# A change to a kernel

A Trainium2 kernel in raw Bass for eight cores. Each change is traced through the code before it is run; then its result is given, and at the end why.

## The inputs

From the reference program:

~~~python
kernel_name = 'mk_sandwich_d1_jaxref_4096_a152df'
def setup_inputs(seed: int = 0):
    np.random.seed(seed)
    _w = jnp.asarray
    def _L0_attn_setup():
        import jax, jax.numpy as jnp
        import numpy as np
        BH = 32
        BW = 32
        key = jax.random.key(seed)
        k1, k2, k3, k4 = jax.random.split(key, 4)
        B, S, K, N = (2, 2048, 4096, 4096)
        data = jax.random.normal(k1, (B, S, K), dtype=jnp.float32)
        weight = jax.random.normal(k2, (N, K), dtype=jnp.float32) * 0.02
        bias = jax.random.normal(k3, (N,), dtype=jnp.float32) * 0.02
        Nb, Kb = (N // BH, K // BW)
        block_on = jax.random.uniform(k4, (Nb, Kb)) < 0.3
        mask = jnp.repeat(jnp.repeat(block_on, BH, axis=0), BW, axis=1).astype(jnp.int32)
        return {'data': data, 'mask': mask, 'weight': weight, 'bias': bias}
    _L0_attn_in = _L0_attn_setup()
    def _L0_ffn_setup():
        import jax, jax.numpy as jnp
        import numpy as np
        NUM_EXPERTS = 4
        HIDDEN = 4096
        RANK = 8
        ALPHA = 8.0
        SCALE = ALPHA / RANK
        key = jax.random.key(seed)
        ks = jax.random.split(key, 6)
        B, T, H, E, R = (4, 4096, HIDDEN, NUM_EXPERTS, RANK)
        x = jax.random.normal(ks[0], (B, T, H), dtype=jnp.float32)
        W_up = jax.random.normal(ks[1], (H, H), dtype=jnp.float32) / np.sqrt(H)
        gate_w = jax.random.normal(ks[2], (E, H), dtype=jnp.float32) / np.sqrt(H)
        expert_bias = jnp.zeros((E,), dtype=jnp.float32)
        lora_A = jax.random.normal(ks[3], (E, R, H), dtype=jnp.float32) / np.sqrt(H)
        lora_B = jax.random.normal(ks[4], (E, H, R), dtype=jnp.float32) * 0.01
        return {'x': x, 'W_up': W_up, 'gate_w': gate_w, 'expert_bias': expert_bias, 'lora_A': lora_A, 'lora_B': lora_B}
    _L0_ffn_in = _L0_ffn_setup()
    _d = {
        "L0_attn_data": _L0_attn_in["data"],
        "L0_attn_mask": _L0_attn_in["mask"],
        "L0_attn_weight": _L0_attn_in["weight"],
        "L0_attn_bias": _L0_attn_in["bias"],
        "L0_ffn_W_up": _L0_ffn_in["W_up"],
        "L0_ffn_gate_w": _L0_ffn_in["gate_w"],
        "L0_ffn_expert_bias": _L0_ffn_in["expert_bias"],
        "L0_ffn_lora_A": _L0_ffn_in["lora_A"],
        "L0_ffn_lora_B": _L0_ffn_in["lora_B"],
    }
    _x0 = _d["L0_attn_data"]
    _d["L0_attn_data"] = jax.random.normal(jax.random.fold_in(jax.random.key(seed), 1), (1, 8192, 4096), dtype=_x0.dtype)
    del _x0
    return _d
~~~

## The kernel

This version passes the check below.

~~~python
import numpy as np
import ml_dtypes
from contextlib import ExitStack
import concourse.bass as bass
import concourse.mybir as mybir
from concourse.bass_utils import run_bass_kernel_spmd
F32 = mybir.dt.float32
BF16 = mybir.dt.bfloat16
I32 = mybir.dt.int32
AF = mybir.ActivationFunctionType
ALU = mybir.AluOpType
AX = mybir.AxisListType
D = 4096
T = 1024
TC = 8
KC = 32
JN = 16
NS = 256
HALF = 2048
NCORES = 8
CK = 8
CW = CK * NS
NCH = JN * KC // CK
RING = 12
FIRST = [(0, 0), (1, 0), (0, 1), (1, 1), (2, 0), (2, 1)] + [(j, i) for i in range(2, 5) for j in range(3)] + \
    [(0, 5), (1, 5), (0, 6), (2, 5), (1, 6), (0, 7), (2, 6), (1, 7), (2, 7)]
LAST = [(13, 0), (14, 0), (13, 1), (14, 1), (15, 0), (15, 1)] + [(j, i) for i in range(2, 8) for j in (13, 14, 15)]
ATTN = [(j, i) for j in range(JN) for i in range(TC)]
FFN = FIRST + [(j, i) for j in range(3, 13) for i in range(TC)] + LAST
NB = len(ATTN)
POS = {(3, j, i): s for s, (j, i) in enumerate(ATTN)}
POS.update({(5, j, i): NB + s for s, (j, i) in enumerate(FFN)})
TILE_END = [max(POS[3 if t < JN else 5, t % JN, i] for i in range(TC)) + 1 for t in range(2 * JN)]
TILE_HEAD = [min(POS[3 if t < JN else 5, t % JN, i] for i in range(TC)) for t in range(2 * JN)]
ROW_END = [max(POS[5, j, i] for j in range(JN)) for i in range(TC)]
TR_A = [5, 7, 10, 13, 16, 19, 21, 24]
TR_B = [6, 8, 11, 14, 17, 20, 22, 25]
SQ_A = [0, 0, 0, 9, 12, 15, 18, 21]
SQ_B = [0, 0, 0, 10, 13, 16, 19, 22]
GATE = [7, 9, 12, 15, 18, 21, 23, 26]
def build_program():
    nc = bass.Bass("TRN2", target_bir_lowering=False, dynamic_dma_scratch_size=4096)
    i_x = nc.dram_tensor("x", [T, D], F32, kind="ExternalInput").ap()
    i_mw = nc.dram_tensor("mw", [NCH, 128, CW], I32, kind="ExternalInput").ap()
    i_bw = nc.dram_tensor("bw", [NCH, 128, CW], F32, kind="ExternalInput").ap()
    i_bu = nc.dram_tensor("bu", [NCH, 128, CW], F32, kind="ExternalInput").ap()
    i_ag = nc.dram_tensor("agh", [128, 32 * 36], F32, kind="ExternalInput").ap()
    i_bb = nc.dram_tensor("bb", [32, D], F32, kind="ExternalInput").ap()
    i_bias = nc.dram_tensor("bias", [1, D], F32, kind="ExternalInput").ap()
    i_eb = nc.dram_tensor("ebias", [1, 4], F32, kind="ExternalInput").ap()
    i_id = nc.dram_tensor("ident", [128, 128], BF16, kind="ExternalInput").ap()
    i_g = nc.dram_tensor("gmat", [128, 128], BF16, kind="ExternalInput").ap()
    i_tw = nc.dram_tensor("tiew", [1, 4], F32, kind="ExternalInput").ap()
    d_xmid = nc.dram_tensor("xmid", [T, D], F32, kind="Internal").ap()
    o_y = nc.dram_tensor("y", [T, D], F32, kind="ExternalOutput").ap()
    with ExitStack() as st:
        sb = lambda n, s, d: st.enter_context(nc.sbuf_tensor(n, s, d))
        psum = lambda n, s, d: st.enter_context(nc.psum_tensor(n, s, d))
        sem = lambda n: st.enter_context(nc.semaphore(n))
        fm = sb("fm", [128, KC * 1024], BF16)
        mo = sb("mo", [128, TC * 4096], BF16)
        wr = sb("wr", [128, RING * CW], BF16)
        stage = sb("stage", [128, 4 * CW], F32)
        agb = sb("agb", [128, 32 * 36], BF16)
        zfm = sb("zfm", [128, T], BF16)
        biasb = sb("biasb", [128, 2 * NS], BF16)
        bbj = sb("bbj", [128, 3 * NS], BF16)
        identb = sb("identb", [128, 128], BF16)
        gmatb = sb("gmatb", [128, 128], BF16)
        psj = sb("psj", [128, 4 * 64], BF16)
        bm = sb("bm", [128, 4 * 64], BF16)
        acc = sb("acc", [128, 2 * 128], F32)
        junk = sb("junk", [128, NS], BF16)
        bnst = sb("bnst", [128, 8 * 6], F32)
        bnmv = sb("bnmv", [128, 2 * 4], F32)
        rq1 = sb("rq1", [128, 2 * 4], F32)
        st2 = sb("st2", [128, 6 * 8], F32)
        st3 = sb("st3", [128, 8 * 6], F32)
        st4 = sb("st4", [128, 8 * 7], F32)
        hs3 = sb("hs3", [128, 8 * 4], F32)
        lg = sb("lg", [128, 4], F32)
        lgm = sb("lgm", [128, 2], F32)
        ohm = sb("ohm", [128, 8], F32)
        zpb = sb("zpb", [128, 32], BF16)
        ebias_b = sb("ebias_b", [128, 4], F32)
        tiew_b = sb("tiew_b", [128, 4], F32)
        epsv = sb("epsv", [128, 1], F32)
        pm = [psum("pm%d" % b, [128, 512], F32) for b in range(4)]
        pt = [psum("pt%d" % b, [128, 1024], BF16) for b in range(2)]
        pk = [psum("pk%d" % b, [128, 512], F32) for b in range(2)]
        d_const = [sem("d_const%d" % n) for n in range(2)]
        d_eb = [sem("d_eb%d" % n) for n in range(2)]
        d_ag = sem("d_ag")
        d_bias = [sem("d_bias%d" % n) for n in range(2)]
        d_bb = [sem("d_bb%d" % n) for n in range(3)]
        d_x = [sem("d_x%d" % n) for n in range(8)]
        d_mask = [sem("d_mask%d" % n) for n in range(4)]
        d_w = [sem("d_w%d" % n) for n in range(RING)]
        d_xr = [sem("d_xr%d" % n) for n in range(4)]
        d_xm = [sem("d_xm%d" % n) for n in range(4)]
        d_xf = [sem("d_xf%d" % n) for n in range(4)]
        d_y = [sem("d_y%d" % n) for n in range(4)]
        v_k = sem("v_k")
        v_bn = sem("v_bn")
        v_r1 = sem("v_r1")
        v_seg = sem("v_seg")
        v_bm = sem("v_bm")
        v_wm = sem("v_wm")
        v_ev = sem("v_ev")
        v_s2 = sem("v_s2")
        v_s3 = sem("v_s3")
        v_s4 = sem("v_s4")
        v_res = sem("v_res")
        v_n3 = sem("v_n3")
        v_gate = sem("v_gate")
        v_zt = sem("v_zt")
        v_y = sem("v_y")
        a_sd1 = sem("a_sd1")
        a_n1 = sem("a_n1")
        a_tev = sem("a_tev")
        a_q = sem("a_q")
        a_sd2 = sem("a_sd2")
        a_sd3 = sem("a_sd3")
        a_sd4 = sem("a_sd4")
        a_sq3 = sem("a_sq3")
        a_ev = sem("a_ev")
        a_xc = sem("a_xc")
        t_tr = sem("t_tr")
        t_g = sem("t_g")
        t_mm = sem("t_mm")
        t_z = sem("t_z")
        t_zt = sem("t_zt")
        mof = mo[:, :].bitcast(F32)
        stagei = stage[:, :].bitcast(I32)
        fm_v = fm[:, :].rearrange("p (kc t) -> p kc t", t=1024)
        xin = lambda c: mof[:, (c % 4) * 4096:(c % 4 + 1) * 4096]
        xh1 = lambda c: wr[:, (8 + 2 * (c % 2)) * CW:(10 + 2 * (c % 2)) * CW]
        slot = lambda q: wr[:, (q % RING) * CW:(q % RING + 1) * CW]
        mslot = lambda q: stagei[:, (q % 4) * CW:(q % 4 + 1) * CW]
        xhalf = lambda i, h: stage[:, (i % 2) * 4096 + h * HALF:(i % 2) * 4096 + (h + 1) * HALF]
        mohalf = lambda i, h: mo[:, i * 4096 + h * HALF:i * 4096 + (h + 1) * HALF]
        moblk = lambda j, i: mo[:, i * 4096 + j * NS:i * 4096 + (j + 1) * NS]
        accs = lambda j, i: acc[:, i * 16 + j:i * 16 + j + 1]
        accq = lambda j, i: acc[:, 128 + i * 16 + j:128 + i * 16 + j + 1]
        acc_v = acc[:, :].rearrange("p (s i j) -> p s i j", s=2, j=16)
        SUM, SQ, VAR, SD, R, C = range(6)
        s2 = lambda f, i, n: st2[:, f * 8 + i:f * 8 + i + n]
        s3 = lambda f, i: st3[:, i * 6 + f:i * 6 + f + 1]
        s4 = lambda f, i: st4[:, i * 7 + f:i * 7 + f + 1]
        LN2_SET = [(0, 1), (1, 1), (2, 1), (3, 5)]
        w_cnt = lambda q: 16 * (q // RING + 1)
        def sync_prog(e):
            e.dma_start(out=identb[:, :], in_=i_id[:, :]).then_inc(d_const[0], 16)
            def load_x(c):
                for h in range(2):
                    if c >= 4:
                        e.wait_ge(a_n1, c - 3)
                    e.dma_start(out=xin(c)[:, h * HALF:(h + 1) * HALF],
                                in_=i_x[c * 128:(c + 1) * 128, h * HALF:(h + 1) * HALF]
                                ).then_inc(d_x[(c % 4) * 2 + h], 16)
            def load_mask(q):
                if q >= 4:
                    e.wait_ge(v_seg, q - 3)
                e.dma_start(out=mslot(q), in_=i_mw[q, :, :]).then_inc(d_mask[q % 4], 16)
            for c in range(4):
                load_x(c)
            e.dma_start(out=gmatb[:, :], in_=i_g[:, :]).then_inc(d_const[1], 16)
            for c in range(4, 8):
                load_mask(c - 4)
                load_x(c)
            for q in range(4, NCH):
                load_mask(q)
            for i in range(TC):
                for h in range(2):
                    s = (i % 2) * 2 + h
                    if i < 2:
                        e.wait_ge(v_seg, NCH - 3 + s)
                    else:
                        e.wait_ge(v_n3, 2 * (i - 2) + h + 1)
                        e.wait_ge(a_sq3, 2 * (i - 2) + h + 1)
                        e.wait_ge(d_xm[s], 16 * (i // 2))
                    e.dma_start(out=xhalf(i, h),
                                in_=i_x[i * 128:(i + 1) * 128, h * HALF:(h + 1) * HALF]).then_inc(d_xr[s], 16)
            def load_xmid(i):
                for h in range(2):
                    s = (i % 2) * 2 + h
                    e.wait_ge(d_xm[s], 16 * (i // 2 + 1))
                    if i < 2:
                        e.wait_ge(v_n3, 2 * (i + 6) + h + 1)
                        e.wait_ge(a_sq3, 2 * (i + 6) + h + 1)
                        e.wait_ge(d_xm[s], 16 * 4)
                    else:
                        e.wait_ge(d_y[s], 16 * (i // 2))
                    e.dma_start(out=xhalf(i, h),
                                in_=d_xmid[i * 128:(i + 1) * 128, h * HALF:(h + 1) * HALF]).then_inc(d_xf[s], 16)
            load_xmid(0)
            load_xmid(1)
            for i in range(TC):
                for h in range(2):
                    e.wait_ge(v_y, 2 * i + h + 1)
                    e.dma_start(out=o_y[i * 128:(i + 1) * 128, h * HALF:(h + 1) * HALF],
                                in_=xhalf(i, h)).then_inc(d_y[(i % 2) * 2 + h], 16)
                if i + 2 < TC:
                    load_xmid(i + 2)
            for s in range(4):
                e.wait_ge(d_y[s], 16 * 4)
                e.wait_ge(d_xm[s], 16 * 4)
        def gpsimd_prog(e):
            def load_w(t, c):
                q = 4 * t + c
                src = i_bw if t < JN else i_bu
                if t >= 3:
                    e.wait_ge(t_mm, TILE_END[t - 3])
                e.dma_start(out=slot(q), in_=src[q % NCH, :, :]).then_inc(d_w[q % RING], 16)
            def load_bias(j):
                if j >= 2:
                    e.wait_ge(v_ev, TILE_END[j - 2])
                e.dma_start(out=biasb[:, (j % 2) * NS:(j % 2 + 1) * NS],
                            in_=i_bias[0:1, j * NS:(j + 1) * NS].broadcast_to([128, NS])
                            ).then_inc(d_bias[j % 2], 16)
            def load_bb(j):
                if j >= 3:
                    e.wait_ge(t_mm, TILE_END[JN + j - 3])
                e.dma_start(out=bbj[0:32, (j % 3) * NS:(j % 3 + 1) * NS],
                            in_=i_bb[:, j * NS:(j + 1) * NS]).then_inc(d_bb[j % 3], 16)
            load_bias(0)
            load_bias(1)
            for c in range(4):
                e.wait_ge(d_x[((c + 3) % 4) * 2 + 1], 16 * ((c + 3) // 4 + 1))
                load_w(0, c)
            e.dma_start(out=agb[:, :], in_=i_ag[:, :]).then_inc(d_ag, 16)
            e.wait_ge(d_x[7], 32)
            for c in range(4):
                load_w(1, c)
            for c in range(4):
                e.wait_ge(t_tr, 4 * 7 if c < 2 else 4 * 8)
                load_w(2, c)
            e.wait_ge(v_k, 4)
            for j in range(3):
                load_bb(j)
            for t in range(3, 2 * JN):
                for c in range(4):
                    load_w(t, c)
                if 2 <= t - 1 < JN:
                    load_bias(t - 1)
                if t - JN >= 3:
                    load_bb(t - JN)
        def tensor_prog(e):
            def transposes(n, src, groups):
                for g in groups:
                    seq = 4 * n + g
                    if seq >= 2:
                        e.wait_ge(a_tev, seq - 1)
                    for u in range(8):
                        kc = g * 8 + u
                        ins = e.transpose(pt[g % 2][:, u * 128:(u + 1) * 128],
                                          src[:, kc * 128:(kc + 1) * 128], identb[:, :])
                    ins.then_inc(t_tr, 1)
            def mask_groups(q):
                e.wait_ge(v_seg, q + 1)
                if q >= 2:
                    e.wait_ge(v_bm, q - 1)
                e.matmul(pk[q % 2][:, 0:64], gmatb[:, :], psj[:, (q % 4) * 64:(q % 4 + 1) * 64],
                         start=True, stop=True).then_inc(t_g, 1)
            def acc_chunk(bank, t, i, c, stop):
                for u in range(CK):
                    k = c * CK + u
                    ins = e.matmul(bank[:, 0:NS], fm[:, k * 1024 + i * 128:k * 1024 + (i + 1) * 128],
                                   slot(4 * t + c)[:, u * NS:(u + 1) * NS],
                                   start=(k == 0), stop=(stop and k == KC - 1))
                return ins
            def bank_free(s):
                if s >= 4:
                    if s - 4 < NB:
                        e.wait_ge(v_ev, s - 3)
                    else:
                        e.wait_ge(a_ev, 2 * (s - 4 - NB) + 2)
            def attn_block(j, i):
                s = POS[3, j, i]
                bank_free(s)
                for c in range(4):
                    if s == TILE_HEAD[j]:
                        e.wait_ge(v_wm, 4 * j + c + 1)
                    ins = acc_chunk(pm[s % 4], j, i, c, True)
                ins.then_inc(t_mm, 1)
            def gates(i):
                e.wait_ge(a_tev, 32 + 4 * i + 4)
                if i >= 2:
                    e.wait_ge(v_zt, i - 1)
                for k in range(KC):
                    ins = e.matmul(pk[i % 2][:, 0:36], fm[:, k * 1024 + i * 128:k * 1024 + (i + 1) * 128],
                                   agb[:, k * 36:(k + 1) * 36], start=(k == 0), stop=(k == KC - 1))
                ins.then_inc(t_z, 1)
            def z_transpose(i):
                e.wait_ge(v_gate, 6 * i + 6)
                e.transpose(pk[i % 2][:, :].bitcast(BF16)[0:32, 512:640], zpb[:, :], identb[:, :]).then_inc(t_zt, 1)
            def ffn_block(j, i):
                s = POS[5, j, i]
                t = JN + j
                bank_free(s)
                for c in range(4):
                    if s == TILE_HEAD[t]:
                        e.wait_ge(d_w[(4 * t + c) % RING], w_cnt(4 * t + c))
                    acc_chunk(pm[s % 4], t, i, c, False)
                    if j == 0 and c == 1:
                        z_transpose(i)
                if j == 0:
                    e.wait_ge(v_zt, i + 1)
                if s == TILE_HEAD[t]:
                    e.wait_ge(d_bb[j % 3], 16 * (j // 3 + 1))
                e.matmul(pm[s % 4][:, 0:NS], zfm[:, i * 128:(i + 1) * 128],
                         bbj[:, (j % 3) * NS:(j % 3 + 1) * NS], start=False, stop=True).then_inc(t_mm, 1)
            e.wait_ge(d_const[0], 16)
            for c in range(5):
                e.wait_ge(a_n1, c + 1)
                transposes(c, xh1(c), range(4))
            e.wait_ge(d_const[1], 16)
            mask_groups(0)
            e.wait_ge(a_n1, 6)
            transposes(5, xh1(5), range(4))
            mask_groups(1)
            e.wait_ge(a_n1, 7)
            transposes(6, xh1(6), range(4))
            e.wait_ge(a_tev, 16)
            for c in range(4):
                if c == 1:
                    mask_groups(2)
                    e.wait_ge(a_n1, 8)
                    transposes(7, xh1(7), range(4))
                if c == 2:
                    mask_groups(3)
                e.wait_ge(v_wm, c + 1)
                for i in range(4):
                    ins = acc_chunk(pm[i], 0, i, c, True)
                    if c == 3:
                        ins.then_inc(t_mm, 1)
            mask_groups(4)
            e.wait_ge(a_tev, 32)
            for j in range(JN):
                for i in range(TC):
                    if j == 0 and i < 4:
                        continue
                    attn_block(j, i)
                    if j == 0 and i < 7:
                        mask_groups(i + 1)
                    elif i % 2 == 0 and j + 1 < JN:
                        mask_groups(4 * (j + 1) + i // 2)
                    if j == JN - 1:
                        for r in range(TC):
                            mid_tensor(e, r, i, transposes, gates)
            for n, (j, i) in enumerate(FFN):
                ffn_block(j, i)
                for r in range(TC):
                    mid_tensor(e, r, 8 + n, transposes, gates)
        def mid_tensor(e, r, p, transposes, gates):
            if p == TR_A[r]:
                e.wait_ge(v_n3, 2 * r + 1)
                transposes(TC + r, mo[:, r * 4096:(r + 1) * 4096], (0, 1))
            if p == TR_B[r]:
                e.wait_ge(v_n3, 2 * r + 2)
                transposes(TC + r, mo[:, r * 4096:(r + 1) * 4096], (2, 3))
            if p == GATE[r]:
                if r == 0:
                    e.wait_ge(d_ag, 16)
                    e.wait_ge(v_bm, NCH)
                gates(r)
        def vector_prog(e):
            def ln1(c):
                for h in range(2):
                    e.wait_ge(d_x[(c % 4) * 2 + h], 16 * (c // 4 + 1))
                    for u in range(4):
                        n = 4 * h + u
                        e.bn_stats(bnst[:, 6 * n:6 * n + 6], xin(c)[:, n * 512:(n + 1) * 512]).then_inc(v_bn, 1)
                b = c % 4
                e.wait_ge(v_bn, 9 * c + 8)
                e.bn_aggr(bnmv[:, 2 * b:2 * b + 2], bnst[:, :]).then_inc(v_bn, 1)
                e.wait_ge(a_sd1, c + 1)
                e.reciprocal(rq1[:, 2 * b:2 * b + 1], bnmv[:, 2 * b + 1:2 * b + 2]).then_inc(v_r1, 1)
                e.wait_ge(v_r1, 2 * c + 1)
                e.scalar_tensor_tensor(rq1[:, 2 * b + 1:2 * b + 2], in0=bnmv[:, 2 * b:2 * b + 1], scalar=-1.0,
                                       in1=rq1[:, 2 * b:2 * b + 1], op0=ALU.mult, op1=ALU.mult).then_inc(v_r1, 1)
            def mask_sum(q):
                e.wait_ge(d_mask[q % 4], 16 * (q // 4 + 1))
                if q >= 4:
                    e.wait_ge(t_g, q - 3)
                with nc.allow_low_precision(reason="a block sum of mask ints is compared with zero"):
                    e.tensor_reduce(out=psj[:, (q % 4) * 64:(q % 4 + 1) * 64],
                                    in_=mslot(q).rearrange("p (g w) -> p g w", w=32),
                                    axis=AX.X, op=ALU.add).then_inc(v_seg, 1)
            def mask_apply(q):
                b = bm[:, (q % 4) * 64:(q % 4 + 1) * 64]
                e.wait_ge(t_g, q + 1)
                if q >= 4:
                    e.wait_ge(v_wm, q - 3)
                e.tensor_single_scalar(out=b, in_=pk[q % 2][:, 0:64], scalar=0.0, op=ALU.is_gt).then_inc(v_bm, 1)
                e.wait_ge(d_w[q % RING], w_cnt(q))
                e.wait_ge(v_bm, q + 1)
                ap = slot(q).rearrange("p (g w) -> p g w", w=32)
                e.tensor_tensor(out=ap, in0=ap, in1=b.unsqueeze(2).broadcast_to([128, 64, 32]),
                                op=ALU.mult).then_inc(v_wm, 1)
            def evict(j, i):
                s = POS[3, j, i]
                if i == 0:
                    e.wait_ge(d_bias[j % 2], 16 * (j // 2 + 1))
                e.wait_ge(t_mm, s + 1)
                e.scalar_tensor_tensor(out=moblk(j, i), in0=pm[s % 4][:, 0:NS], scalar=1.0,
                                       in1=biasb[:, (j % 2) * NS:(j % 2 + 1) * NS],
                                       op0=ALU.mult, op1=ALU.add, accum_out=accs(j, i)).then_inc(v_ev, 1)
            def ln2(g):
                i, n = LN2_SET[g]
                e.wait_ge(v_ev, POS[3, JN - 1, i + n - 1] + 1)
                e.wait_ge(a_q, POS[3, JN - 1, i + n - 1] + 1)
                e.reduce_sum(st2[:, 0:16].rearrange("p (f i) -> p f i", i=8)[:, :, i:i + n],
                             acc_v[:, :, i:i + n, :], axis=AX.X).then_inc(v_s2, 1)
                e.wait_ge(v_s2, 4 * g + 1)
                e.tensor_mul(s2(VAR, i, n), s2(SUM, i, n), s2(SUM, i, n)).then_inc(v_s2, 1)
                e.wait_ge(v_s2, 4 * g + 2)
                e.scalar_tensor_tensor(s2(VAR, i, n), in0=s2(SQ, i, n), scalar=float(D), in1=s2(VAR, i, n),
                                       op0=ALU.mult, op1=ALU.subtract).then_inc(v_s2, 1)
            def ln2_r(g):
                i, n = LN2_SET[g]
                e.wait_ge(a_sd2, g + 1)
                e.reciprocal(s2(R, i, n), s2(SD, i, n)).then_inc(v_s2, 1)
            def residual(i, h):
                n = (i % 2) * 2 + h
                e.wait_ge(d_xr[n], 16 * (i // 2 + 1))
                e.wait_ge(v_s2, 4 * min(i, 3) + 4)
                e.scalar_tensor_tensor(out=xhalf(i, h), in0=mohalf(i, h), scalar=s2(R, i, 1),
                                       in1=xhalf(i, h), op0=ALU.mult, op1=ALU.add,
                                       accum_out=hs3[:, 4 * i + h:4 * i + h + 1]).then_inc(v_res, 1)
            def ln3(i):
                e.wait_ge(v_res, 2 * i + 2)
                e.wait_ge(a_sq3, 2 * i + 2)
                e.reduce_sum(st3[:, i * 6:i * 6 + 2], hs3[:, 4 * i:4 * i + 4].rearrange("p (f h) -> p f h", h=2),
                             axis=AX.X).then_inc(v_s3, 1)
                e.wait_ge(v_s3, 5 * i + 1)
                e.tensor_mul(s3(VAR, i), s3(SUM, i), s3(SUM, i)).then_inc(v_s3, 1)
                e.wait_ge(v_s3, 5 * i + 2)
                e.scalar_tensor_tensor(s3(VAR, i), in0=s3(SQ, i), scalar=float(D), in1=s3(VAR, i),
                                       op0=ALU.mult, op1=ALU.subtract).then_inc(v_s3, 1)
                e.tensor_scalar(s3(C, i), s3(SUM, i), 1.0 / D, None, ALU.mult).then_inc(v_s3, 1)
            def ln3_r(i):
                e.wait_ge(a_sd3, i + 1)
                e.reciprocal(s3(R, i), s3(SD, i)).then_inc(v_s3, 1)
            def apply3(i):
                e.wait_ge(v_s3, 5 * i + 5)
                for h in range(2):
                    e.tensor_scalar(out=mohalf(i, h), in0=xhalf(i, h), scalar1=s3(C, i),
                                    scalar2=s3(R, i), op0=ALU.subtract,
                                    op1=ALU.mult).then_inc(v_n3, 1)
            def gate(i):
                b = 6 * i
                z = pk[i % 2]
                e.wait_ge(t_z, i + 1)
                e.tensor_add(lg[:, :], z[:, 32:36], ebias_b[:, :]).then_inc(v_gate, 1)
                e.wait_ge(v_gate, b + 1)
                e.reduce_max(lgm[:, 0:1], lg[:, :], axis=AX.X).then_inc(v_gate, 1)
                e.wait_ge(v_gate, b + 2)
                e.scalar_tensor_tensor(ohm[:, 0:4], in0=lg[:, :], scalar=lgm[:, 0:1], in1=tiew_b[:, :],
                                       op0=ALU.is_ge, op1=ALU.mult).then_inc(v_gate, 1)
                e.wait_ge(v_gate, b + 3)
                e.reduce_max(lgm[:, 1:2], ohm[:, 0:4], axis=AX.X).then_inc(v_gate, 1)
                e.wait_ge(v_gate, b + 4)
                e.tensor_scalar(ohm[:, 4:8], ohm[:, 0:4], lgm[:, 1:2], None, ALU.is_equal).then_inc(v_gate, 1)
                e.wait_ge(v_gate, b + 5)
                if i >= 1:
                    e.wait_ge(t_zt, i)
                e.tensor_tensor(out=zpb[:, :].rearrange("p (x r) -> p x r", r=8),
                                in0=z[:, 0:32].rearrange("p (x r) -> p x r", r=8),
                                in1=ohm[:, 4:8].unsqueeze(2).broadcast_to([128, 4, 8]),
                                op=ALU.mult).then_inc(v_gate, 1)
            def z_copy(i):
                e.wait_ge(t_zt, i + 1)
                e.tensor_copy(out=zfm[0:32, i * 128:(i + 1) * 128],
                              in_=pk[i % 2][:, :].bitcast(BF16)[0:32, 512:640]).then_inc(v_zt, 1)
            def c2_all():
                e.wait_ge(v_s2, 16)
                e.scalar_tensor_tensor(s2(C, 0, 8), in0=s2(SUM, 0, 8), scalar=-1.0 / D, in1=s2(R, 0, 8),
                                       op0=ALU.mult, op1=ALU.mult).then_inc(v_s2, 1)
            def ln4(i):
                b = 6 * i
                e.wait_ge(a_ev, 2 * (ROW_END[i] - NB) + 2)
                e.reduce_sum(st4[:, i * 7:i * 7 + 2], acc_v[:, :, i, :], axis=AX.X).then_inc(v_s4, 1)
                e.wait_ge(v_s4, b + 1)
                e.tensor_mul(s4(VAR, i), s4(SUM, i), s4(SUM, i)).then_inc(v_s4, 1)
                e.wait_ge(v_s4, b + 2)
                e.scalar_tensor_tensor(s4(VAR, i), in0=s4(SQ, i), scalar=float(D), in1=s4(VAR, i),
                                       op0=ALU.mult, op1=ALU.subtract).then_inc(v_s4, 1)
                e.wait_ge(a_sd4, i + 1)
                e.reciprocal(s4(R, i), s4(SD, i)).then_inc(v_s4, 1)
                e.wait_ge(v_s4, b + 4)
                e.scalar_tensor_tensor(s4(C, i), in0=s4(SUM, i), scalar=-1.0 / D, in1=s4(R, i),
                                       op0=ALU.mult, op1=ALU.mult).then_inc(v_s4, 1)
                e.wait_ge(v_s4, b + 5)
                e.wait_ge(v_s2, 17)
                e.tensor_add(s4(C + 1, i), s4(C, i), s2(C, i, 1)).then_inc(v_s4, 1)
            def final(i):
                for h in range(2):
                    e.wait_ge(a_xc, 2 * i + h + 1)
                    e.scalar_tensor_tensor(out=xhalf(i, h), in0=mohalf(i, h), scalar=s4(R, i),
                                           in1=xhalf(i, h), op0=ALU.mult, op1=ALU.add).then_inc(v_y, 1)
            e.memset(epsv[:, :], 1e-5).then_inc(v_k, 1)
            e.memset(zfm[:, :], 0.0).then_inc(v_k, 1)
            e.memset(bbj[:, :], 0.0).then_inc(v_k, 1)
            e.memset(psj[:, :], 0.0).then_inc(v_k, 1)
            e.wait_ge(v_k, 4)
            for c in range(TC):
                ln1(c)
                if c >= 4:
                    mask_sum(c - 4)
                if c >= 5:
                    mask_apply(c - 5)
            mask_apply(3)
            mask_sum(4)
            e.wait_ge(a_n1, TC)
            for j in range(JN - 1):
                for i in range(TC):
                    evict(j, i)
                    q = 4 * (j + 1) + (i + 1) // 2
                    if i % 2 == 0:
                        mask_apply(q)
                    elif q < NCH:
                        mask_sum(q)
            J = JN - 1
            e.wait_ge(d_eb[0], 16)
            e.wait_ge(d_eb[1], 16)
            evict(J, 0)
            ln2(0)
            ln2_r(0)
            residual(0, 0)
            evict(J, 1)
            residual(0, 1)
            evict(J, 2)
            ln2(1)
            ln2_r(1)
            ln3(0)
            ln3_r(0)
            apply3(0)
            residual(1, 0)
            ln2(2)
            evict(J, 3)
            residual(1, 1)
            ln2_r(2)
            evict(J, 4)
            ln3(1)
            ln3_r(1)
            evict(J, 5)
            apply3(1)
            evict(J, 6)
            evict(J, 7)
            gate(0)
            ln2(3)
            residual(2, 0)
            ln2_r(3)
            z_copy(0)
            residual(2, 1)
            ln3(2)
            gate(1)
            ln3_r(2)
            z_copy(1)
            apply3(2)
            residual(3, 0)
            residual(3, 1)
            ln3(3)
            ln3_r(3)
            apply3(3)
            for i in range(4, TC + 2):
                if i < TC:
                    residual(i, 0)
                    residual(i, 1)
                gate(i - 2)
                z_copy(i - 2)
                if i < TC:
                    ln3(i)
                    ln3_r(i)
                    apply3(i)
            c2_all()
            for i in range(TC):
                ln4(i)
                final(i)
        def scalar_prog(e):
            def sqrt(sm, cnt, dst, src, done):
                e.wait_ge(sm, cnt)
                e.activation(dst, src, AF.Sqrt, bias=epsv[:, 0:1], scale=1.0 / (D * D)).then_inc(done, 1)
            def tev(n, i, groups):
                for g in groups:
                    e.wait_ge(t_tr, 4 * n + g + 1)
                    e.copy(out=fm_v[:, g * 8:(g + 1) * 8, i * 128:(i + 1) * 128],
                           in_=pt[g % 2][:, :].rearrange("p (a b) -> p a b", b=128)).then_inc(a_tev, 1)
            def square(j, i):
                s = POS[3, j, i]
                e.wait_ge(v_ev, s + 1)
                if s >= 1:
                    e.wait_ge(a_q, s)
                e.activation(junk[:, :], moblk(j, i), AF.Square, accum_out=accq(j, i)).then_inc(a_q, 1)
            def sqrt2(g):
                i, n = LN2_SET[g]
                sqrt(v_s2, 4 * g + 3, s2(SD, i, n), s2(VAR, i, n), a_sd2)
            def sqrt3(i):
                sqrt(v_s3, 5 * i + 3, s3(SD, i), s3(VAR, i), a_sd3)
            def sq3(i, h):
                n = (i % 2) * 2 + h
                e.wait_ge(v_res, 2 * i + h + 1)
                e.dma_start(out=d_xmid[i * 128:(i + 1) * 128, h * HALF:(h + 1) * HALF],
                            in_=xhalf(i, h)).then_inc(d_xm[n], 16)
                e.activation(mohalf(i, h), xhalf(i, h), AF.Square,
                             accum_out=hs3[:, 4 * i + 2 + h:4 * i + 3 + h]).then_inc(a_sq3, 1)
            def ffn_evict(n):
                j, i = FFN[n]
                s = NB + n
                e.wait_ge(t_mm, s + 1)
                e.activation(out=moblk(j, i), in_=pm[s % 4][:, 0:NS], func=AF.Identity,
                             accum_out=accs(j, i)).then_inc(a_ev, 1)
                if n == 0:
                    e.wait_ge(a_q, NB)
                else:
                    e.wait_ge(a_ev, 2 * n)
                e.activation(out=junk[:, :], in_=pm[s % 4][:, 0:NS], func=AF.Square,
                             accum_out=accq(j, i)).then_inc(a_ev, 1)
            def close(i):
                sqrt(v_s4, 6 * i + 3, s4(SD, i), s4(VAR, i), a_sd4)
                e.wait_ge(v_s4, 6 * i + 6)
                for h in range(2):
                    e.wait_ge(d_xf[(i % 2) * 2 + h], 16 * (i // 2 + 1))
                    e.activation(xhalf(i, h), xhalf(i, h), AF.Identity, bias=s4(C + 1, i), scale=1.0).then_inc(a_xc, 1)
            e.dma_start(out=ebias_b[:, :], in_=i_eb.broadcast_to([128, 4])).then_inc(d_eb[0], 16)
            e.dma_start(out=tiew_b[:, :], in_=i_tw.broadcast_to([128, 4])).then_inc(d_eb[1], 16)
            e.wait_ge(v_k, 1)
            for c in range(TC):
                b = c % 4
                e.wait_ge(v_bn, 9 * c + 9)
                e.activation(bnmv[:, 2 * b + 1:2 * b + 2], bnmv[:, 2 * b + 1:2 * b + 2], AF.Sqrt,
                             bias=epsv[:, 0:1], scale=1.0).then_inc(a_sd1, 1)
                e.wait_ge(v_r1, 2 * c + 2)
                if c >= 2:
                    e.wait_ge(t_tr, 4 * (c - 1))
                e.activation(xh1(c), xin(c), AF.Identity, bias=rq1[:, 2 * b + 1:2 * b + 2],
                             scale=rq1[:, 2 * b:2 * b + 1]).then_inc(a_n1, 1)
                if c >= 1:
                    tev(c - 1, c - 1, range(4))
            tev(TC - 1, TC - 1, range(4))
            for j in range(JN - 1):
                for i in range(TC):
                    square(j, i)
            J = JN - 1
            square(J, 0)
            sqrt2(0)
            sq3(0, 0)
            square(J, 1)
            sq3(0, 1)
            square(J, 2)
            sqrt2(1)
            sqrt3(0)
            sq3(1, 0)
            sqrt2(2)
            square(J, 3)
            tev(TC, 0, (0, 1))
            sq3(1, 1)
            square(J, 4)
            sqrt3(1)
            tev(TC, 0, (2, 3))
            square(J, 5)
            square(J, 6)
            square(J, 7)
            sqrt2(3)
            tev(TC + 1, 1, (0, 1))
            sq3(2, 0)
            for n in range(len(FFN)):
                p = 8 + n
                ffn_evict(n)
                for i in range(1, TC):
                    if i >= 2 and p == TR_A[i]:
                        tev(TC + i, i, (0, 1))
                    if p == TR_B[i]:
                        tev(TC + i, i, (2, 3))
                if p == 8:
                    sq3(2, 1)
                    sqrt3(2)
                for i in range(3, TC):
                    if p == SQ_A[i]:
                        sq3(i, 0)
                    if p == SQ_B[i]:
                        sq3(i, 1)
                        sqrt3(i)
                for i in range(TC):
                    if NB + n == ROW_END[i]:
                        close(i)
        with nc.Block() as blk:
            blk.sync(sync_prog)
            blk.tensor(tensor_prog)
            blk.vector(vector_prog)
            blk.scalar(scalar_prog)
            blk.gpsimd(gpsimd_prog)
    return nc
def _host_layout(inputs):
    x = np.asarray(inputs["L0_attn_data"], np.float32).reshape(8192, D)
    mask = np.ascontiguousarray(np.asarray(inputs["L0_attn_mask"], np.int32).T)
    WT = np.ascontiguousarray(np.asarray(inputs["L0_attn_weight"], np.float32).T)
    WU = np.ascontiguousarray(np.asarray(inputs["L0_ffn_W_up"], np.float32).T)
    def chunks(a):
        return np.ascontiguousarray(
            a.reshape(KC // CK, CK, 128, JN, NS).transpose(3, 0, 2, 1, 4).reshape(NCH, 128, CW))
    mw = chunks(mask)
    bw = chunks(WT)
    bu = chunks(WU)
    lA = np.asarray(inputs["L0_ffn_lora_A"], np.float32).reshape(32, D)
    gw = np.asarray(inputs["L0_ffn_gate_w"], np.float32)
    AG = np.concatenate([lA, gw], axis=0)
    agh = np.ascontiguousarray(
        AG.T.reshape(KC, 128, 36).transpose(1, 0, 2).reshape(128, KC * 36))
    bb = np.ascontiguousarray(
        np.asarray(inputs["L0_ffn_lora_B"], np.float32).transpose(0, 2, 1).reshape(32, D))
    bias = np.asarray(inputs["L0_attn_bias"], np.float32).reshape(1, D)
    ebias = np.asarray(inputs["L0_ffn_expert_bias"], np.float32).reshape(1, 4)
    ident = np.eye(128, dtype=ml_dtypes.bfloat16)
    gmat = np.zeros((128, 128), dtype=ml_dtypes.bfloat16)
    for g in range(4):
        gmat[g * 32:(g + 1) * 32, g * 32:(g + 1) * 32] = 1
    tiew = np.array([[4.0, 3.0, 2.0, 1.0]], dtype=np.float32)
    shared = dict(mw=mw, bw=bw, bu=bu, agh=agh, bb=bb, bias=bias, ebias=ebias,
                  ident=ident, gmat=gmat, tiew=tiew)
    in_maps = []
    for c in range(NCORES):
        m = dict(shared)
        m["x"] = np.ascontiguousarray(x[c * T:(c + 1) * T])
        in_maps.append(m)
    return in_maps
def kernel(**inputs):
    in_maps = _host_layout(inputs)
    nc = build_program()
    res = run_bass_kernel_spmd(nc, in_maps, core_ids=list(range(NCORES)))
    out = np.concatenate([np.asarray(r["y"], np.float32) for r in res.results], axis=0)
    return np.ascontiguousarray(out.reshape(1, 8192, D))
~~~

## The check

Each version is built for the chip and then run in the instruction-level simulator with its race detector on. The run must end, and the outputs must be finite and agree with the reference within bounds. A version can fail by a data race, a semaphore race, a deadlock, NaN or inf, wrong values, a read of memory that it has not written, or a refusal by the build. The simulator fills memory that was never written with NaN and refuses most reads of bytes that still belong to an earlier tile. The race detector takes semaphore waits and drains, with what follows from them, as order. Queue order serves between TensorE's matmuls and transposes, except in the row-tile case below; on another engine it does not order a compute instruction's write after an earlier compute instruction's read, whatever the distance. It also counts as data races, when nothing orders them, two engines on one PSUM bank and 32-partition quadrant, reads included; two matmuls from different row tiles of one tiling mode into one bank and quadrant; and two Pool instructions in which different Q7 cores both read or both write the same 16 partitions, the cores being counted from each operand's start partition. A wait on an engine's compute instruction covers its earlier compute instructions. Most reads of SBUF or PSUM bytes last written under another tensor's name are refused, padding included.

## Change 1, to the kernel above

~~~diff
--- before.py
+++ after.py
@@ -24,9 +24,12 @@
 RING = 12
 FIRST = [(0, 0), (1, 0), (0, 1), (1, 1), (2, 0), (2, 1)] + [(j, i) for i in range(2, 5) for j in range(3)] + \
     [(0, 5), (1, 5), (0, 6), (2, 5), (1, 6), (0, 7), (2, 6), (1, 7), (2, 7)]
-LAST = [(13, 0), (14, 0), (13, 1), (14, 1), (15, 0), (15, 1)] + [(j, i) for i in range(2, 8) for j in (13, 14, 15)]
+LAST = [(12, 0), (13, 0), (15, 0), (12, 1), (13, 1), (15, 1), (12, 2), (14, 0), (13, 2), (14, 1), (15, 2), (14, 2)] + \
+    [(j, i) for i in range(3, 8) for j in (12, 13, 14, 15)]
+XBUF = [0, 1, 2, 0, 3, 1, 4, 0, 5, 1, 2, 3, 4, 0, 5, 1]
+XUSE = [XBUF[:n].count(XBUF[n]) for n in range(16)]
 ATTN = [(j, i) for j in range(JN) for i in range(TC)]
-FFN = FIRST + [(j, i) for j in range(3, 13) for i in range(TC)] + LAST
+FFN = FIRST + [(j, i) for j in range(3, 12) for i in range(TC)] + LAST
 NB = len(ATTN)
 POS = {(3, j, i): s for s, (j, i) in enumerate(ATTN)}
 POS.update({(5, j, i): NB + s for s, (j, i) in enumerate(FFN)})
@@ -64,7 +67,7 @@
         agb = sb("agb", [128, 32 * 36], BF16)
         zfm = sb("zfm", [128, T], BF16)
         biasb = sb("biasb", [128, 2 * NS], BF16)
-        bbj = sb("bbj", [128, 3 * NS], BF16)
+        bbj = sb("bbj", [128, 4 * NS], BF16)
         identb = sb("identb", [128, 128], BF16)
         gmatb = sb("gmatb", [128, 128], BF16)
         psj = sb("psj", [128, 4 * 64], BF16)
@@ -92,14 +95,15 @@
         d_eb = [sem("d_eb%d" % n) for n in range(2)]
         d_ag = sem("d_ag")
         d_bias = [sem("d_bias%d" % n) for n in range(2)]
-        d_bb = [sem("d_bb%d" % n) for n in range(3)]
+        d_bb = [sem("d_bb%d" % n) for n in range(4)]
         d_x = [sem("d_x%d" % n) for n in range(8)]
         d_mask = [sem("d_mask%d" % n) for n in range(4)]
         d_w = [sem("d_w%d" % n) for n in range(RING)]
+        d_wl = sem("d_wl")
         d_xr = [sem("d_xr%d" % n) for n in range(4)]
         d_xm = [sem("d_xm%d" % n) for n in range(4)]
-        d_xf = [sem("d_xf%d" % n) for n in range(4)]
-        d_y = [sem("d_y%d" % n) for n in range(4)]
+        d_xf = [sem("d_xf%d" % n) for n in range(6)]
+        d_y = [sem("d_y%d" % n) for n in range(6)]
         v_k = sem("v_k")
         v_bn = sem("v_bn")
         v_r1 = sem("v_r1")
@@ -132,12 +136,16 @@
         t_zt = sem("t_zt")
         mof = mo[:, :].bitcast(F32)
         stagei = stage[:, :].bitcast(I32)
-        fm_v = fm[:, :].rearrange("p (kc t) -> p kc t", t=1024)
+        stageb = stage[:, :].bitcast(BF16)
+        fmf = fm[:, :].bitcast(F32)
         xin = lambda c: mof[:, (c % 4) * 4096:(c % 4 + 1) * 4096]
         xh1 = lambda c: wr[:, (8 + 2 * (c % 2)) * CW:(10 + 2 * (c % 2)) * CW]
-        slot = lambda q: wr[:, (q % RING) * CW:(q % RING + 1) * CW]
+        slot = lambda q: (wr[:, (q % RING) * CW:(q % RING + 1) * CW] if q < 2 * NCH - 4 else
+                          stageb[:, (q % 4) * CW:(q % 4 + 1) * CW])
         mslot = lambda q: stagei[:, (q % 4) * CW:(q % 4 + 1) * CW]
         xhalf = lambda i, h: stage[:, (i % 2) * 4096 + h * HALF:(i % 2) * 4096 + (h + 1) * HALF]
+        xfin = lambda n: (stage[:, 4096 + XBUF[n] * HALF:4096 + (XBUF[n] + 1) * HALF] if XBUF[n] < 2 else
+                          fmf[:, (XBUF[n] - 2) * HALF:(XBUF[n] - 1) * HALF])
         mohalf = lambda i, h: mo[:, i * 4096 + h * HALF:i * 4096 + (h + 1) * HALF]
         moblk = lambda j, i: mo[:, i * 4096 + j * NS:i * 4096 + (j + 1) * NS]
         accs = lambda j, i: acc[:, i * 16 + j:i * 16 + j + 1]
@@ -149,6 +157,7 @@
         s4 = lambda f, i: st4[:, i * 7 + f:i * 7 + f + 1]
         LN2_SET = [(0, 1), (1, 1), (2, 1), (3, 5)]
         w_cnt = lambda q: 16 * (q // RING + 1)
+        bslot = lambda j: 3 if j == JN - 1 else j % 3
         def sync_prog(e):
             e.dma_start(out=identb[:, :], in_=i_id[:, :]).then_inc(d_const[0], 16)
             def load_x(c):
@@ -181,37 +190,45 @@
                         e.wait_ge(d_xm[s], 16 * (i // 2))
                     e.dma_start(out=xhalf(i, h),
                                 in_=i_x[i * 128:(i + 1) * 128, h * HALF:(h + 1) * HALF]).then_inc(d_xr[s], 16)
-            def load_xmid(i):
-                for h in range(2):
-                    s = (i % 2) * 2 + h
-                    e.wait_ge(d_xm[s], 16 * (i // 2 + 1))
-                    if i < 2:
-                        e.wait_ge(v_n3, 2 * (i + 6) + h + 1)
-                        e.wait_ge(a_sq3, 2 * (i + 6) + h + 1)
-                        e.wait_ge(d_xm[s], 16 * 4)
-                    else:
-                        e.wait_ge(d_y[s], 16 * (i // 2))
-                    e.dma_start(out=xhalf(i, h),
-                                in_=d_xmid[i * 128:(i + 1) * 128, h * HALF:(h + 1) * HALF]).then_inc(d_xf[s], 16)
-            load_xmid(0)
-            load_xmid(1)
-            for i in range(TC):
-                for h in range(2):
-                    e.wait_ge(v_y, 2 * i + h + 1)
-                    e.dma_start(out=o_y[i * 128:(i + 1) * 128, h * HALF:(h + 1) * HALF],
-                                in_=xhalf(i, h)).then_inc(d_y[(i % 2) * 2 + h], 16)
-                if i + 2 < TC:
-                    load_xmid(i + 2)
+            for n in range(16):
+                i, h = n // 2, n % 2
+                e.wait_ge(v_y, n + 1)
+                e.dma_start(out=o_y[i * 128:(i + 1) * 128, h * HALF:(h + 1) * HALF],
+                            in_=xfin(n)).then_inc(d_y[XBUF[n]], 16)
+            for b in range(6):
+                e.wait_ge(d_y[b], 16 * XBUF.count(b))
             for s in range(4):
-                e.wait_ge(d_y[s], 16 * 4)
                 e.wait_ge(d_xm[s], 16 * 4)
         def gpsimd_prog(e):
             def load_w(t, c):
                 q = 4 * t + c
                 src = i_bw if t < JN else i_bu
+                if t == 2 * JN - 1:
+                    if c == 0:
+                        e.wait_ge(d_xm[0], 16 * 4)
+                        e.wait_ge(d_xm[1], 16 * 4)
+                        e.wait_ge(v_n3, 14)
+                        e.wait_ge(a_sq3, 14)
+                    e.dma_start(out=slot(q), in_=src[q % NCH, :, :]).then_inc(d_wl, 16)
+                    return
                 if t >= 3:
                     e.wait_ge(t_mm, TILE_END[t - 3])
                 e.dma_start(out=slot(q), in_=src[q % NCH, :, :]).then_inc(d_w[q % RING], 16)
+            def load_xmid(n):
+                i, h = n // 2, n % 2
+                b = XBUF[n]
+                if XUSE[n] > 0:
+                    e.wait_ge(d_y[b], 16 * XUSE[n])
+                elif b < 2:
+                    e.wait_ge(v_n3, 16)
+                    e.wait_ge(a_sq3, 16)
+                    e.wait_ge(d_xm[2 + b], 16 * 4)
+                else:
+                    e.wait_ge(t_mm, ROW_END[b - 2] + 1)
+                    e.wait_ge(t_z, b - 1)
+                e.wait_ge(d_xm[(i % 2) * 2 + h], 16 * (i // 2 + 1))
+                e.dma_start(out=xfin(n), in_=d_xmid[i * 128:(i + 1) * 128, h * HALF:(h + 1) * HALF]
+                            ).then_inc(d_xf[b], 16)
             def load_bias(j):
                 if j >= 2:
                     e.wait_ge(v_ev, TILE_END[j - 2])
@@ -219,10 +236,11 @@
                             in_=i_bias[0:1, j * NS:(j + 1) * NS].broadcast_to([128, NS])
                             ).then_inc(d_bias[j % 2], 16)
             def load_bb(j):
-                if j >= 3:
+                if 3 <= j < JN - 1:
                     e.wait_ge(t_mm, TILE_END[JN + j - 3])
-                e.dma_start(out=bbj[0:32, (j % 3) * NS:(j % 3 + 1) * NS],
-                            in_=i_bb[:, j * NS:(j + 1) * NS]).then_inc(d_bb[j % 3], 16)
+                b = bslot(j)
+                e.dma_start(out=bbj[0:32, b * NS:(b + 1) * NS],
+                            in_=i_bb[:, j * NS:(j + 1) * NS]).then_inc(d_bb[b], 16)
             load_bias(0)
             load_bias(1)
             for c in range(4):
@@ -238,13 +256,16 @@
             e.wait_ge(v_k, 4)
             for j in range(3):
                 load_bb(j)
-            for t in range(3, 2 * JN):
+            for t in list(range(3, 2 * JN - 3)) + [2 * JN - 1, 2 * JN - 3, 2 * JN - 2]:
+                if t == 2 * JN - 3:
+                    load_xmid(0)
+                    load_xmid(1)
                 for c in range(4):
                     load_w(t, c)
-                if 2 <= t - 1 < JN:
-                    load_bias(t - 1)
                 if t - JN >= 3:
                     load_bb(t - JN)
+            for n in range(2, 16):
+                load_xmid(n)
         def tensor_prog(e):
             def transposes(n, src, groups):
                 for g in groups:
@@ -265,7 +286,7 @@
             def acc_chunk(bank, t, i, c, stop):
                 for u in range(CK):
                     k = c * CK + u
-                    ins = e.matmul(bank[:, 0:NS], fm[:, k * 1024 + i * 128:k * 1024 + (i + 1) * 128],
+                    ins = e.matmul(bank[:, 0:NS], fm[:, i * 4096 + k * 128:i * 4096 + (k + 1) * 128],
                                    slot(4 * t + c)[:, u * NS:(u + 1) * NS],
                                    start=(k == 0), stop=(stop and k == KC - 1))
                 return ins
@@ -288,7 +309,7 @@
                 if i >= 2:
                     e.wait_ge(v_zt, i - 1)
                 for k in range(KC):
-                    ins = e.matmul(pk[i % 2][:, 0:36], fm[:, k * 1024 + i * 128:k * 1024 + (i + 1) * 128],
+                    ins = e.matmul(pk[i % 2][:, 0:36], fm[:, i * 4096 + k * 128:i * 4096 + (k + 1) * 128],
                                    agb[:, k * 36:(k + 1) * 36], start=(k == 0), stop=(k == KC - 1))
                 ins.then_inc(t_z, 1)
             def z_transpose(i):
@@ -300,16 +321,19 @@
                 bank_free(s)
                 for c in range(4):
                     if s == TILE_HEAD[t]:
-                        e.wait_ge(d_w[(4 * t + c) % RING], w_cnt(4 * t + c))
+                        if j == JN - 1:
+                            e.wait_ge(d_wl, 16 * 4)
+                        else:
+                            e.wait_ge(d_w[(4 * t + c) % RING], w_cnt(4 * t + c))
                     acc_chunk(pm[s % 4], t, i, c, False)
                     if j == 0 and c == 1:
                         z_transpose(i)
                 if j == 0:
                     e.wait_ge(v_zt, i + 1)
                 if s == TILE_HEAD[t]:
-                    e.wait_ge(d_bb[j % 3], 16 * (j // 3 + 1))
+                    e.wait_ge(d_bb[bslot(j)], 16 if j == JN - 1 else 16 * (j // 3 + 1))
                 e.matmul(pm[s % 4][:, 0:NS], zfm[:, i * 128:(i + 1) * 128],
-                         bbj[:, (j % 3) * NS:(j % 3 + 1) * NS], start=False, stop=True).then_inc(t_mm, 1)
+                         bbj[:, bslot(j) * NS:(bslot(j) + 1) * NS], start=False, stop=True).then_inc(t_mm, 1)
             e.wait_ge(d_const[0], 16)
             for c in range(5):
                 e.wait_ge(a_n1, c + 1)
@@ -497,8 +521,8 @@
             def final(i):
                 for h in range(2):
                     e.wait_ge(a_xc, 2 * i + h + 1)
-                    e.scalar_tensor_tensor(out=xhalf(i, h), in0=mohalf(i, h), scalar=s4(R, i),
-                                           in1=xhalf(i, h), op0=ALU.mult, op1=ALU.add).then_inc(v_y, 1)
+                    e.scalar_tensor_tensor(out=xfin(2 * i + h), in0=mohalf(i, h), scalar=s4(R, i),
+                                           in1=xfin(2 * i + h), op0=ALU.mult, op1=ALU.add).then_inc(v_y, 1)
             e.memset(epsv[:, :], 1e-5).then_inc(v_k, 1)
             e.memset(zfm[:, :], 0.0).then_inc(v_k, 1)
             e.memset(bbj[:, :], 0.0).then_inc(v_k, 1)
@@ -585,8 +609,7 @@
             def tev(n, i, groups):
                 for g in groups:
                     e.wait_ge(t_tr, 4 * n + g + 1)
-                    e.copy(out=fm_v[:, g * 8:(g + 1) * 8, i * 128:(i + 1) * 128],
-                           in_=pt[g % 2][:, :].rearrange("p (a b) -> p a b", b=128)).then_inc(a_tev, 1)
+                    e.copy(out=fm[:, i * 4096 + g * 1024:i * 4096 + (g + 1) * 1024], in_=pt[g % 2][:, :]).then_inc(a_tev, 1)
             def square(j, i):
                 s = POS[3, j, i]
                 e.wait_ge(v_ev, s + 1)
@@ -621,8 +644,8 @@
                 sqrt(v_s4, 6 * i + 3, s4(SD, i), s4(VAR, i), a_sd4)
                 e.wait_ge(v_s4, 6 * i + 6)
                 for h in range(2):
-                    e.wait_ge(d_xf[(i % 2) * 2 + h], 16 * (i // 2 + 1))
-                    e.activation(xhalf(i, h), xhalf(i, h), AF.Identity, bias=s4(C + 1, i), scale=1.0).then_inc(a_xc, 1)
+                    e.wait_ge(d_xf[XBUF[2 * i + h]], 16 * (XUSE[2 * i + h] + 1))
+                    e.activation(xfin(2 * i + h), xfin(2 * i + h), AF.Identity, bias=s4(C + 1, i), scale=1.0).then_inc(a_xc, 1)
             e.dma_start(out=ebias_b[:, :], in_=i_eb.broadcast_to([128, 4])).then_inc(d_eb[0], 16)
             e.dma_start(out=tiew_b[:, :], in_=i_tw.broadcast_to([128, 4])).then_inc(d_eb[1], 16)
             e.wait_ge(v_k, 1)
~~~

### Trace

1. The diff in order.
   - Schedule: `LAST` is rebuilt over columns 12 to 15, `FFN` takes j in 3..11 before it, and `XBUF`/`XUSE` are new.
   - `bbj` grows from 3 to 4 slots, `d_bb` to 4, `d_xf` and `d_y` to 6, and `d_wl` is new.
   - Views: `stageb`, `fmf` and `xfin` are new, `fm_v` goes, `slot` sends q >= 252 to `stageb`, and `bslot` is new.
   - Sync queue: `load_xmid` goes; the y stores take `xfin(n)` and `d_y[XBUF[n]]`.
   - Pool queue: `load_w` has a branch for t = 31, `load_xmid` arrives, `load_bb` uses `bslot`, the main loop is reordered, and two lines on `load_bias` are removed.
   - TensorE: `fm` is indexed row-major by i, and the head waits use `d_wl` and `bslot`.
   - VectorE `final`, ScalarE `tev` and ScalarE `close` use the new views.

2. Schedule. The first 12 entries of `LAST` are (12,0), (13,0), (15,0), (12,1), (13,1), (15,1), (12,2), (14,0), (13,2), (14,1), (15,2), (14,2). Each of columns 12 to 15 appears for rows 0 to 2 once. Then come 5 x 4 = 20 entries, 32 in all. 24 + 72 + 32 = 128, so every `POS[5, j, i]` exists and the tables build.

3. Space. In bytes per partition: fm 65536, mo 65536, wr 49152, stage 32768, together 212992. The small tensors: agb 2304, zfm 2048, biasb 1024, bbj 2048, identb and gmatb 512, psj and bm 1024, acc 1024, junk 512, bnst 192, bnmv and rq1 64, st2 192, st3 192, st4 224, hs3 128, lg, lgm, ohm, zpb, ebias_b, tiew_b and epsv 156, together 11644. The total is 224636. The Trainium skill's SBUF page gives 224 KiB active per partition, 229376 bytes; less the 4096 of `dynamic_dma_scratch_size` that is 225280. 644 bytes remain, and rounding the small tensors up to 32 bytes takes about 100. It fits.

4. View bounds. `stageb` has 16384 bf16 elements; q = 252..255 gives q % 4 = 0..3, elements 0 to 8191, which is fp32 0 to 4095. `xfin` with buffers 0 and 1 starts at fp32 4096, so the two do not overlap. `fmf` has 16384 fp32; buffers 2 to 5 cover 0 to 8191, which are bf16 rows 0 to 3 of 4096 each. All are in range.

5. The new `fm` layout. Does a reader meet bytes that its writer has not placed? `tev` writes `fm[:, i * 4096 + g * 1024: ...]` from `pt[g % 2][:, :]`, with u in 0..7 at u * 128. So k = 8g + u sits at i * 4096 + k * 128, exactly what `acc_chunk` and `gates` read. The first attention blocks follow `e.wait_ge(a_tev, 16)`, rows 0 to 3 complete; the others follow `a_tev` 32. Layout and order agree.

6. The removed lines in the Pool loop: `if 2 <= t - 1 < JN:` and `load_bias(t - 1)`. Is `load_bias` for j >= 2 issued anywhere else? The remaining calls are `load_bias(0)` and `load_bias(1)` before the first weight loads. The new loop body is `load_xmid(0)` and `load_xmid(1)` when `t == 2 * JN - 3`, `load_w(t, c)` for four c, then `load_bb` when `t - JN >= 3`; after it come `load_xmid(2)` to `load_xmid(15)`. None touches `d_bias`, and no other queue increments it.
   Final counts are therefore d_bias[0] = 16 and d_bias[1] = 16.
   The waits are unchanged: `if i == 0: e.wait_ge(d_bias[j % 2], 16 * (j // 2 + 1))`. For j = 0 it needs d_bias[0] >= 16, met. For j = 1 it needs d_bias[1] >= 16, met. For j = 2 it needs d_bias[0] >= 32, which nothing supplies.

7. What stops after that. VectorE runs in order, so `evict(2, 0)` stands at its wait and `v_ev` stays at 16. In `attn_block`, `bank_free(s)` asks `v_ev` >= s - 3, so s = 19 is the last block with its bank free and s = 20 needs 17. TensorE stops there with `t_mm` = 20. ScalarE `square(2, 0)` needs `v_ev` >= 17 and stops. Pool at t = 5 needs `t_mm` >= `TILE_END[2]` = 24 and stops. Sync waits on `v_seg` for a later mask slot, which only VectorE advances. No queue can release VectorE.

8. Could anything fail sooner? Up to that point the changed code that runs is the `fm` layout, the fourth `bbj` slot under `memset(bbj[:, :], 0.0)`, and `load_bb(0..2)` behind `v_k` 4. `bslot` gives 0, 1, 2 there, as before. The `tev` copy reads one `pt` bank behind `t_tr`, and the next transposes into that bank wait on `a_tev` as they did. No new unordered access is found in this part.

9. The tail, briefly. `load_w(31, c)` writes stage fp32 0 to 4095 after `v_n3` 14, `a_sq3` 14 and both `d_xm` counts of 64, which cover rows 0, 2, 4 and 6. `load_xmid(0)` takes fp32 4096 onward after `v_n3` 16, `a_sq3` 16 and d_xm[2] 64. Buffers 2 to 5 are taken after `ROW_END[b - 2] + 1` and `t_z` of the same row. `d_wl` sums four loads, and the reader asks for the full 64. No fault is seen, though none of it is reached.

10. Weighing. The build is expected to go through: shapes and engines are legal and space suffices. The missing bias loads stop VectorE at `evict(2, 0)` on every schedule, before any of the rearranged tail. The forecast is a hang in attention column 2.

Verdict before the run: it deadlocks (chance of passing: 2 in 100).

### Result

The version deadlocked.

~~~text
DeadlockException: Deadlock detected!
simulate(): machine quiescent with 5 timeline(s) still parked — deadlock:
  Core 0: DVE is stuck at I-10373 (EventSemaphore, just before kernel.py:430): d_bias0 (Sem105) is 16 and must be >= 32. Everything found on this core that adds to it has run; PL I-12719 (DMACopy, kernel.py:235) is the last in program order.
  Core 0: PL is stuck at I-12763 (EventSemaphore, just before kernel.py:216): t_mm (Sem183) is 19 and must be >= 24. PE I-1301 (Matmult, kernel.py:289) would add 1, but comes 35 instructions after I-1266, where PE is stuck; 236 more instructions would add to it.
  Core 0: PE is stuck at I-1266 (EventSemaphore, just before kernel.py:284): v_seg (Sem159) is 13 and must be >= 14. DVE I-10386 (TensorReduce, kernel.py:411) would add 1, but comes 13 instructions after I-10373, where DVE is stuck; 50 more instructions would add to it.
  Core 0: ACT is stuck at I-11677 (EventSemaphore, just before kernel.py:618): v_ev (Sem162) is 16 and must be >= 17. DVE I-10375 (TensorScalarPtr, kernel.py:430) would add 1, but comes 2 instructions after I-10373, where DVE is stuck; 111 more instructions would add to it.
  Core 0: SP is stuck at I-102 (EventSemaphore, just before kernel.py:173): v_seg (Sem159) is 13 and must be >= 14. DVE I-10386 (TensorReduce, kernel.py:411) would add 1, but comes 13 instructions after I-10373, where DVE is stuck; 50 more instructions would add to it.
~~~

## Trying a fix

Step 6 found this: d_bias0 is 16 and must be >= 32, with DVE parked before the column 2 bias read. PE stopped at v_seg 13 of 14 with t_mm 19, not step 7's 20. The repair must supply `load_bias(2)` to `load_bias(15)` in the Pool loop.

~~~diff
--- before.py
+++ after.py
@@ -263,4 +263,6 @@
                 for c in range(4):
                     load_w(t, c)
+                if 2 <= t - 1 < JN:
+                    load_bias(t - 1)
                 if t - JN >= 3:
                     load_bb(t - JN)
~~~

Loop steps t = 3 to 16 issue biases 2 to 15, so each d_bias semaphore reaches 128 and every wait up to 16 * 8 is met. Each load waits on `v_ev` for the column that held its slot, as before the change. The risk is the tail, now reached for the first time: `xfin` reuse, `d_wl` and the column 15 loads. Its counts close and its buffer reuse is ordered, so a pass is likely. Chance of passing: 90 in 100.

The patched version passed the check.

The pass confirms the diagnosis: with biases 2 to 15 loaded, every queue finishes and the outputs agree with the reference. The rearranged tail, reached here for the first time, showed no fault; the patched version was not run on a chip. The patch cures the fault, adds no order beyond the one these loads had before, and gives up no part of the change. The two lines could as well stand after `load_bb(t - JN)` in the same iteration.

## Why change 1 failed

The deciding rule comes from the code: a wait never passes when its increments do not exist. Before the change, the Pool loop issued one bias load for each of columns 2 to 15, and that kept the counts level with the wait in `evict`. A chip would be harmed too (not run); the Trainium skill's page on hangs lists unsatisfiable semaphore waits as a cause.

The trace in hindsight. Step 6 decided it, and the pass bears it out.

Two points are false: one in step 7, and one number used in steps 1 and 4. Step 7 says "TensorE stops there with `t_mm` = 20" at the bank wait of s = 20. Recounted, `mask_groups(13)` follows block (2, 2), s = 18, and waits for `v_seg` 14, so PE stops before the one block, s = 19, that step 7 still lets it finish. Step 7's Pool, ACT and SP waits are right.

Steps 1 and 4 put the chunks that `slot` sends to `stageb` at q >= 252. `NCH` is 16 * 32 / 8 = 64, so `2 * NCH - 4` is 124, and the four chunks of t = 31 are q = 124 to 127. Their q % 4 is still 0 to 3, so the element ranges of step 4 hold and the forecast is not affected. The sums of steps 2 and 3 recount correctly. The simulator ran the kernel, so step 3's forecast that the tensors fit holds. Step 9's tail was not reached in the failing run; the patched version ran it, and the simulator reported no fault there.

To carry over. When a loop that issues loads is rewritten or reordered, list every load that it issued and recount each semaphore's total increments against the largest value that any wait demands.
